# A change to a kernel

A Trainium2 kernel in raw Bass. Each change is traced through the code before it is run; then its result is given, and at the end why.

## The inputs

The reference program's inputs, by name, type and shape:

~~~text
L0_attn_x: float32 [8, 512, 512]
L0_attn_Wq: float32 [512, 2048]
L0_attn_Wk: float32 [512, 2048]
L0_attn_Wv: float32 [512, 2048]
L0_attn_Wg: float32 [512, 48]
L0_attn_Wo: float32 [2048, 512]
L0_ffn_W_r: float32 [512, 1]
L0_ffn_b_r: float32 [1]
L0_ffn_W1: float32 [512, 2048]
L0_ffn_b1: float32 [2048]
L0_ffn_W2: float32 [2048, 512]
L0_ffn_b2: float32 [512]
L0_ffn_position_ids: int32 [4, 1024]
L0_ffn_cache_position: int32 [1024]
~~~

## The kernel

This version passes the check below. Parts that the changes do not touch are left out, as marked.

~~~python
import numpy as np
import concourse.bass as bass
from concourse import mybir
from concourse.alu_op_type import AluOpType as ALU
B, N, D = 8, 512, 512
H, HD = 16, 128
BS = 64
NB = N // BS
WIN = 64
DFF = 4 * 512
KTOP = int(0.125 * 1024)
EPS = 1e-5
NEG = -1e30
P = 128
T = N // P
C = D // P
FT = DFF // P
EARLY = 4
# ... lines 19 to 27 left out
def consts():
    half = HD // 2
    inv = (np.float32(1.0) / np.float32(BASE) ** (np.arange(half, dtype=np.float32) / np.float32(half))).astype(np.float32)
    th = (np.arange(N, dtype=np.float32)[:, None] * inv[None, :]).astype(np.float32)
# ... lines 32 to 44 left out
    before = np.where(p[:, None] < p[None, :], 1.0, 0.0)
# ... lines 46 to 56 left out
class Region:
    def __init__(self, nc, at):
        self.nc, self.at = nc, at
    def __call__(self, name, shape, dt=F32):
        n = 4
        for s in shape[1:]:
            n *= s
        t = self.nc.alloc_sbuf_tensor_at(name, shape, dt, offset=self.at)
        self.at += -(-n // 32) * 32
        return t
def f32(ap):
    return ap.bitcast(F32)
def build(nc, x, wq, wk, wv, wg, wo, wr, br, w1, b1, w2, b2, rope_d, misc_d, late_d, out):
    keep = Region(nc, -(-nc.sbuf_base // 32) * 32)
    misc = keep("misc", [P, MISCW])
    gates = keep("gates", [P, H * B, 3, T])
    xt_at = keep.at
    xt_hi = keep("xt_hi", [P, B, C, N], F32R)
    xt_lo = keep("xt_lo", [P, B, C, N], F32R)
    phase = keep.at
    banks = [nc.alloc_psum_tensor(f"bank{i}", [P, 512], F32) for i in range(8)]
    o_dram = nc.dram_tensor("o_scratch", [H * B, P, N], F32, kind="Internal").ap()
# ... lines 79 to 81 left out
    qkv = Region(nc, phase)
    weights = Weights(nc, qkv, wq, wk, wv)
    phase = qkv.at
    normalise(nc, phase, banks, misc, m, gates, xt_hi, xt_lo, x, wg, misc_d, weights)
    chunks = Chunks(nc, Region(nc, xt_at), wo, o_dram)
    attend(nc, phase, banks, m, gates, xt_hi, xt_lo, weights, rope_d, o_dram, chunks)
    project_and_route(nc, xt_at, chunks, banks, m, late_d, x, wr, br, w1, b1, w2, b2, out)
class Weights:
    def __init__(self, nc, r, wq, wk, wv):
        self.nc = nc
        self.raw = [r(f"w_raw{k}", [P, C, HD]) for k in range(3)]
# ... lines 93 to 96 left out
        self.split = [nc.alloc_semaphore(f"w{k}_split") for k in range(3)]
    def load(self, sp, h):
        for k in range(3):
            if not isinstance(h, int):
                sp.wait_ge(self.split[k], h * 2)
            sp.dma_start(self.raw[k][:], self.dram[k][:, :, bass.ds(h * HD, HD)]).then_inc(self.loaded[k], 16)
    def high(self, act, h, k):
        act.wait_ge(self.loaded[k], h * 16 + 16)
        self.nc.scalar.activation(self.hi[k][:], self.raw[k][:], ACT.Copy).then_inc(self.split[k], 1)
    def low(self, eng, ops, h, k):
        eng.wait_ge(self.split[k], h * 2 + 1)
        ops.tensor_tensor(self.lo[k][:], self.raw[k][:], f32(self.hi[k][:]), ALU.subtract).then_inc(self.split[k], 1)
def normalise(nc, phase, banks, misc, m, gates, xt_hi, xt_lo, x, wg, misc_d, weights):
    r = Region(nc, phase)
    gates_v = gates[:].rearrange("p (h b) r t -> p h b r t", b=B)
    xin = r("xin", [P, 2, T, D])
    z = r("z", [P, T, D])
# ... lines 114 to 120 left out
    ge = r("ge", [P, N])
# ... lines 122 to 124 left out
    S = nc.alloc_semaphore
# ... lines 126 to 132 left out
    def steps(eng, body):
        body(0, 0, True, False, False)
        body(1, 1, True, True, False)
        with eng.Fori(1, B // 2) as pair:
            for s in range(2):
                body(pair * 2 + s, s, True, True, True)
        body(B, 0, False, True, True)
        body(B + 1, 1, False, False, True)
    with nc.Block() as block:
        @block.sync
        def _(sp):
# ... lines 144 to 151 left out
            weights.load(sp, 0)
# ... lines 153 to 158 left out
        def _(dve):
            def body(i, s, stat, split, gate):
# ... lines 161 to 170 left out
                if split:
# ... lines 172 to 205 left out
        def _(act):
            def body(i, s, stat, split, gate):
                if stat:
                    act.wait_ge(stat_step, i * NSTAT + 9)
                    nc.scalar.activation(sd[:], ve[:], ACT.Sqrt).then_inc(sd_ready, 1)
                if isinstance(i, int) and i == 0:
                    act.wait_ge(wg_loaded, 16)
                    nc.scalar.activation(wg_hi[:], wg_raw[:], ACT.Copy).then_inc(wg_split, 1)
                if split:
                    for c in range(C):
                        act.wait_ge(xt_transposed, (i - 1) * C + c + 1)
                        nc.scalar.activation(xt_hi[:, bass.ds(i - 1, 1), c, :], banks[c][:, :], ACT.Copy).then_inc(xt_hi_ready, 1)
                if gate:
                    act.wait_ge(g_projected, i - 1)
                    nc.scalar.activation(ge[:, :], banks[4][:, :], ACT.Sigmoid).then_inc(g_squashed, 1)
                if stat:
                    act.wait_ge(stat_step, i * NSTAT + NSTAT)
                    for t in range(T):
                        nc.scalar.activation(z[:, t], xin[:, s, t], ACT.Identity, bias=minus[:, t:t + 1],
                                             scale=y[:, t:t + 1]).then_inc(z_ready, 1)
            steps(act, body)
            for k in range(3):
                weights.high(act, 0, k)
        @block.tensor
        def _(pe):
            def body(i, s, stat, split, gate):
                if gate:
                    pe.wait_ge(g_squashed, i - 1)
                    if not stat:
                        pe.wait_ge(g_step, (i - 4) * NG + T)
                    for t in range(T):
                        last = nc.tensor.transpose(banks[5 + s][:, t * P:(t + 1) * P], ge[:, t * P:(t + 1) * P], m("ident"))
                    last.then_inc(g_transposed, 1)
                if stat:
                    pe.wait_ge(z_ready, i * T + T)
                    for c in range(C):
                        for t in range(T):
                            last = nc.tensor.transpose(banks[c][:, t * P:(t + 1) * P], z[:, t, c * P:(c + 1) * P], m("ident"))
                        last.then_inc(xt_transposed, 1)
                if split:
                    pe.wait_ge(xt_lo_ready, i * C)
                    for c in range(C):
                        for w, v in ((wg_hi, xt_hi), (wg_hi, xt_lo), (wg_lo, xt_hi)):
                            last = nc.tensor.matmul(banks[4][:, :], w[:, c, :], v[:, bass.ds(i - 1, 1), c, :],
                                                    start=(c == 0 and w is wg_hi and v is xt_hi), stop=(c == C - 1 and w is wg_lo))
                    last.then_inc(g_projected, 1)
# ... lines 252 to 254 left out
def attend(nc, phase, banks, m, gates, xt_hi, xt_lo, weights, rope_d, o_dram, chunks):
    r = Region(nc, phase)
    rope = r("rope", [P, 2, N])
    s_full = [r(f"s_full{k}", [P, N]) for k in range(2)]
    s_swap = [r(f"s_swap{k}", [P, N]) for k in range(2)]
    qk_hi = [r(f"qk_hi{k}", [P, N], F32R) for k in range(2)]
    qk_lo = [r(f"qk_lo{k}", [P, N], F32R) for k in range(2)]
    cosed = [r(f"cosed{k}", [P, N]) for k in range(2)]
    vt = r("vt", [P, N])
# ... lines 264 to 269 left out
    o_sb = r("o_sb", [P, N])
# ... lines 271 to 278 left out
    assert r.at <= nc.sbuf_usable_end, r.at
# ... lines 280 to 282 left out
    S = nc.alloc_semaphore
    rope_loaded = S("rope_loaded")
    w_hi, w_lo, w_split = weights.hi, weights.lo, weights.split
# ... lines 286 to 310 left out
    def steps(eng, body, start=lambda h: None, spare=lambda: None):
# ... lines 312 to 314 left out
        with eng.Fori(2, B - 1) as b:
            body(b, b, True, True, True, False)
        with eng.Fori(1, H) as h:
            body(h * B - 1, B - 1, True, True, True, h)
            start(h)
            with eng.Fori(0, B - 1) as b:
# ... lines 321 to 325 left out
    with nc.Block() as block:
        @block.sync
        def _(sp):
# ... lines 329 to 332 left out
            def body(u, b, project, score, end, split):
                if split is not False:
                    weights.load(sp, split)
                if project:
                    swap(u, 0)
                    swap(u, 1)
                if end:
                    sp.wait_ge(out_evacuated, u)
                    sp.dma_start(o_dram[bass.ds(u - 2, 1)].rearrange("o p n -> p (o n)"), o_sb[:]).then_inc(out_slot_free, 16)
            sp.dma_start(rope[:].rearrange("p a n -> p (a n)"), rope_d).then_inc(rope_loaded, 16)
            def load_chunks():
                sp.wait_ge(projected[2], H * B)
                chunks.load_first(sp, 0)
# ... lines 346 to 348 left out
        def _(pool):
# ... lines 350 to 361 left out
            def body(u, b, project, score, end, split):
                if project:
                    for k in range(2):
                        turn_cos(u, k)
                        if split is not False:
                            weights.low(pool, nc.gpsimd, split, k)
                    for part in (turn_sin, low):
                        for k in range(2):
                            part(u, k)
                    if split is not False:
                        weights.low(pool, nc.gpsimd, split, 2)
# ... lines 373 to 375 left out
            steps(pool, body, spare=lambda: chunks.low(pool, 0, 0, 1))
        @block.tensor
        def _(pe):
# ... lines 379 to 387 left out
            def body(u, b, project, score, end, split):
# ... lines 389 to 407 left out
                if end:
# ... lines 409 to 413 left out
                    for bank, js in ((6, (0,)), (7, (1,)), (4, (2, 3))):
                        at = 0
                        for j in js:
                            for t in range(j, T):
                                last = nc.tensor.transpose(banks[bank][:, at:at + P],
                                                           probs[:, E1OFF[t] + j * P:E1OFF[t] + (j + 1) * P], m("ident"))
                                at += P
# ... lines 421 to 432 left out
                if end:
                    n = 0
                    for j in range(T):
# ... lines 436 to 438 left out
                        w = N - PTQ0[j]
                        for v, p in ((v_hi, pt_hi), (v_hi, pt_lo), (v_lo, pt_hi)):
                            last = nc.tensor.matmul(banks[6][:, PTQ0[j]:N], v[:, j, :], p[:, PTOFF[j]:PTOFF[j] + w],
# ... lines 442 to 449 left out
        def _(act):
# ... lines 451 to 456 left out
            def split_weights(h, k):
                act.wait_ge(projected[k], h * B)
                weights.high(act, h, k)
            def high(u, k):
                act.wait_ge(roped[k], u + 1)
                if not (isinstance(u, int) and u == 0):
                    act.wait_ge(scores_ready, u * T)
                nc.scalar.activation(qk_hi[k][:], s_full[k][:], ACT.Copy).then_inc(hi_done[k], 1)
# ... lines 465 to 482 left out
            def body(u, b, project, score, end, split):
                for k in range(2):
                    if project:
                        evacuate(u, k)
                    if split is not False:
                        split_weights(split, k)
                if end:
                    for g in range(3):
                        pt_high(u, g)
                if score:
                    for t in (3, 2):
                        exp_of_row(u, t)
                        exp_of_window(u, t)
                if project:
                    high(u, 0)
                    if score:
                        act.wait_ge(v_transposed, u)
                    evacuate(u, 2)
                if score:
                    exp_of_row(u, 1)
                    exp_of_window(u, 1)
                if end:
                    act.wait_ge(out_ready, u - 1)
                    act.wait_ge(out_slot_free, (u - 2) * 16 + 16)
                    nc.scalar.activation(o_sb[:], banks[6][:, :], ACT.Copy).then_inc(out_evacuated, 1)
                if project:
                    high(u, 1)
                if score:
                    act.wait_ge(cmp_step, (u - 1) * NC + 3)
                    nc.scalar.activation(sc, sc, ACT.Exp).then_inc(exp_cmp, 1)
                    exp_of_row(u, 0)
                    exp_of_window(u, 0)
                    act.wait_ge(v_transposed, u)
                    nc.scalar.activation(v_hi[:].rearrange("p t d -> p (t d)"), banks[7][:, :], ACT.Copy).then_inc(v_hi_done, 1)
                if split is not False:
                    split_weights(split, 2)
            steps(act, body, spare=lambda: chunks.high_first(act, 0))
        @block.vector
        def _(dve):
# ... lines 522 to 541 left out
            def mix(t, part, to):
                b0, b1 = part
                nb = b1 - b0
                e = banks[t][:, b0 * BS:b1 * BS].rearrange("p (n s) -> p n s", s=BS)
                return nc.vector.scalar_tensor_tensor(out=to.rearrange("p (n s) -> p n s", s=BS), in0=e, scalar=coef[:, 1, t:t + 1],
                                                      in1=cb[:, t, b0:b1].rearrange("p (n o) -> p n o", o=1).to_broadcast([P, nb, BS]),
# ... lines 548 to 560 left out
            def body(u, b, project, score, end, split):
# ... lines 562 to 613 left out
            nc.vector.memset(f32(pt_lo[:, PTOFF[3]:PTOFF[3] + P]), 0.0).then_inc(zeros_set, 1)
            nc.vector.memset(sc, 0.0).then_inc(zeros_set, 1)
            nc.vector.tensor_copy(ident_h[:], m("ident")).then_inc(zeros_set, 1)
            nc.vector.tensor_copy(causal_h[:], m("causal")).then_inc(zeros_set, 1)
            dve.wait_ge(zeros_set, 5)
            steps(dve, body, spare=lambda: chunks.low_wo(dve, 0))
class Chunks:
    def __init__(self, nc, r, wo, o_dram):
        self.nc = nc
# ... lines 623 to 631 stand in the diff
        self.wo_v = wo.rearrange("(k g p) d -> k p g d", p=P, g=self.G)
        S = nc.alloc_semaphore
        self.raw_loaded = [S("raw_loaded0"), S("raw_loaded1")]
        self.hi_split, self.lo_split, self.chunk_used = S("hi_split"), S("lo_split"), S("chunk_used")
        self.wo_hi_split, self.wo_lo_split = S("wo_hi_split"), S("wo_lo_split")
    def load_first(self, sp, k):
        if k:
            sp.wait_ge(self.wo_lo_split, k)
        sp.dma_start(self.o_raw[0][:], self.wo_v[k]).then_inc(self.raw_loaded[0], 16)
        if k:
            sp.wait_ge(self.lo_split, k)
        sp.dma_start(self.o_raw[1][:], self.o_v[:, k * self.G:(k + 1) * self.G, 0, :]).then_inc(self.raw_loaded[1], 16)
    def high_first(self, act, k):
        act.wait_ge(self.raw_loaded[0], k * 16 + 16)
        self.nc.scalar.activation(self.wo_hi[:, k * self.G:(k + 1) * self.G, :], self.o_raw[0][:], ACT.Copy).then_inc(self.wo_hi_split, 1)
        act.wait_ge(self.raw_loaded[1], k * 16 + 16)
        if k >= 2:
            act.wait_ge(self.chunk_used, k + 1)
        self.nc.scalar.activation(self.o_hi[k % 2][:], self.o_raw[1][:], ACT.Copy).then_inc(self.hi_split, 1)
    def low_wo(self, dve, k):
        dve.wait_ge(self.wo_hi_split, k + 1)
        self.nc.vector.tensor_tensor(self.wo_lo[:, k * self.G:(k + 1) * self.G, :], self.o_raw[0][:],
                                     f32(self.wo_hi[:, k * self.G:(k + 1) * self.G, :]), ALU.subtract).then_inc(self.wo_lo_split, 1)
    def low(self, pool, b, k, slot):
        pool.wait_ge(self.hi_split, b * self.K + k + 1)
        self.nc.gpsimd.tensor_tensor(self.o_lo[k % 2][:], self.o_raw[slot][:], f32(self.o_hi[k % 2][:]),
                                     ALU.subtract).then_inc(self.lo_split, 1)
def project_and_route(nc, at, chunks, banks, m, late_d, x, wr, br, w1, b1, w2, b2, out):
    r = Region(nc, chunks.end)
    zsel_hi = r("zsel_hi", [P, C, B * P], F32R)
    zsel_lo = r("zsel_lo", [P, C, B * P], F32R)
    place = r("place", [P, B, N], F32R)
    weight = r("weight", [P, B, T])
    base_dram = nc.dram_tensor("base_scratch", [B, P, T, D], F32, kind="Internal").ap()
    G, K, wo_hi, wo_lo = chunks.G, chunks.K, chunks.wo_hi, chunks.wo_lo
    o_raw, o_hi, o_lo, o_v = chunks.o_raw, chunks.o_hi, chunks.o_lo, chunks.o_v
    raw_loaded, hi_split, lo_split, chunk_used = chunks.raw_loaded, chunks.hi_split, chunks.lo_split, chunks.chunk_used
    wo_lo_split = chunks.wo_lo_split
    xin = r("xin2", [P, T, D])
    x1 = r("x1", [P, T, D])
    z2 = r("z2", [P, T, D])
    wr_all = r("wr_all", [P, D])
    late = r("late", [P, 3 * P])
    before, slots, ones = (late[:, k * P:(k + 1) * P] for k in range(3))
    junk = r("junk", [P, D])
    diag = r("diag", [P, N])
# ... lines 678 to 681 left out
    wraw, wcol, count, sel, unsel, selcum, slot_sb = (r(k, [P, T]) for k in ("wraw", "wcol", "count", "sel", "unsel", "selcum", "slot_sb"))
    assert r.at <= nc.sbuf_usable_end, r.at
    S = nc.alloc_semaphore
    small_loaded = S("small_loaded")
    x_loaded, acc_ready, x1_ready = S("x2_loaded"), S("acc_ready"), S("x1_ready")
    step, sd_ready, z2_ready = S("route_step"), S("sd2_ready"), S("z2_ready")
    diag_ready, row_ready, sel_ready, slot_ready = S("diag_ready"), S("row_ready"), S("sel_ready"), S("slot_ready")
    onehot_ready, zsel_ready, place_ready = S("onehot_ready"), S("zsel_ready"), S("place_ready")
    zsel_hi_done, zsel_lo_done, place_done = S("zsel_hi_done"), S("zsel_lo_done"), S("place_done")
# ... lines 691 to 704 stand in the diff
            def load_o(b, k):
                sp.wait_ge(lo_split, b * K + k - 1)
                sp.dma_start(o_raw[k % 2][:], o_v[:, k * G:(k + 1) * G, bass.ds(b, 1), :].rearrange("p g o n -> p (g o) n"))\
                    .then_inc(raw_loaded[k % 2], 16)
            def load_x(b):
                sp.wait_ge(x1_ready, b * T + 1)
# ... lines 711 to 722 stand in the diff
            for k in range(1, K):
                chunks.load_first(sp, k)
                if k == 1:
                    sp.dma_start(wr_all[:], wr.rearrange("d o -> o d").to_broadcast([P, D])).then_inc(small_loaded, 16)
                    sp.dma_start(late[:], late_d).then_inc(small_loaded, 16)
                    sp.dma_start(br_all[:], br.rearrange("(o d) -> o d", o=1).to_broadcast([P, 1])).then_inc(small_loaded, 16)
# ... lines 729 to 734 stand in the diff
        def _(act):
            def high(b, k):
                act.wait_ge(raw_loaded[k % 2], b * 32 + (k // 2) * 16 + 48)
                act.wait_ge(chunk_used, b * K + k + 1)
# ... lines 739 to 755 stand in the diff
                                     ACT.Copy).then_inc(zsel_hi_done, 1)
                act.wait_ge(place_ready, b + 1)
                nc.scalar.activation(place[:, bass.ds(b, 1), :], banks[7][:, :], ACT.Copy).then_inc(place_done, 1)
# ... lines 759 to 764 stand in the diff
        def _(pool):
            nc.gpsimd.memset(y[:], 0.0).then_inc(chunk_used, 1)
            nc.gpsimd.memset(yy[:], 0.0).then_inc(chunk_used, 1)
            nc.gpsimd.memset(sd[:], 0.0).then_inc(x1_ready, 1)
            nc.gpsimd.memset(ve[:], 0.0).then_inc(base_stored, 16)
            for k in range(1, K):
                chunks.low(pool, 0, k, 1)
            with pool.Fori(0, B - 1) as b:
                for k in range(K):
                    chunks.low(pool, b + 1, k, k % 2)
            first, rest = ex_gpsimd(pool)
            for f in range(EARLY):
                first(f)
# ... lines 778 to 788 stand in the diff
                    for g in range(G):
                        for o, w in ((o_hi, wo_hi), (o_hi, wo_lo), (o_lo, wo_hi)):
                            last = nc.tensor.matmul(banks[t][:, :], o[k % 2][:, g, t * P:(t + 1) * P], w[:, k * G + g, :],
                                                    start=(k == 0 and n == 0), stop=(k == K - 1 and n == 3 * G - 1))
# ... lines 793 to 818 stand in the diff
                        last = nc.tensor.matmul(banks[6][:, c * P:(c + 1) * P], z2[:, t, c * P:(c + 1) * P], onehot[:, t, :],
                                                start=(t == 0), stop=(t == T - 1))
                last.then_inc(zsel_ready, 1)
                for t in range(T):
# ... lines 823 to 831 stand in the diff
            batches(pe, body)
            rest()
        @block.vector
        def _(dve):
            v = nc.vector
            def body(b, more):
                at = [0]
                def after():
                    dve.wait_ge(step, b * NS + at[0])
                def did(ins):
                    ins.then_inc(step, 1)
                    at[0] += 1
                dve.wait_ge(x_loaded, b * 16 + 16)
                dve.wait_ge(base_stored, b * 16 + 16)
                for t in range(T):
                    if t < T - 1:
                        dve.wait_ge(acc_ready, b * (T - 1) + t + 1)
                    else:
                        dve.wait_ge(chunk_used, b * K + K + 2)
                    v.tensor_tensor(x1[:, t], xin[:, t], banks[t][:, :], ALU.add).then_inc(x1_ready, 1)
                for t in range(T):
                    dve.wait_ge(x1_ready, b * T + t + 2)
                    did(v.bn_stats(stats[:, t], x1[:, t]))
                after()
                v.memset(yy[:], 0.0)
                for t in range(T):
# ... lines 858 to 863 stand in the diff
                did(v.tensor_tensor(yy[:], y[:], y[:], ALU.mult))
                after()
                did(v.tensor_tensor(yy[:], yy[:], ve[:], ALU.mult))
                after()
                did(v.tensor_scalar(yy[:], yy[:], -0.5, 1.5, ALU.mult, ALU.add))
                after()
                did(v.tensor_tensor(y[:], yy[:], y[:], ALU.mult))
# ... lines 871 to 876 stand in the diff
                    after()
# ... lines 878 to 892 stand in the diff
                    did(v.tensor_scalar(junk[:], banks[4 if more else 6][:, :], wcol[:, t:t + 1], None, ALU.is_ge, ALU.add,
                                        accum_out=count[:, t:t + 1]))
                after()
                did(v.tensor_scalar(sel[:], count[:], float(KTOP), None, ALU.is_lt))
                after()
                did(v.tensor_copy(selcum[:, 1:2], sel[:, 0:1]))
                v.tensor_scalar(unsel[:], sel[:], -1.0, 1.0, ALU.mult, ALU.add).then_inc(step, 1)
                at[0] += 1
                after()
                did(v.tensor_tensor(selcum[:, 2:3], selcum[:, 1:2], sel[:, 1:2], ALU.add))
# ... lines 903 to 909 stand in the diff
                dve.wait_ge(slot_ready, b + 1)
                did(v.tensor_copy(slot_sb[:], banks[5 if more else 6][:, 0:T]))
                after()
# ... lines 913 to 920 stand in the diff
                assert at[0] == NS, (at[0], NS)
            v.memset(selcum[:], 0.0)
            for k in range(1, K):
                chunks.low_wo(dve, k)
# ... lines 925 to 947 stand in the diff
    bias_loaded = S("bias_loaded")
    w_loaded = [S("w12_loaded0"), S("w12_loaded1")]
    w1_hi_done, w1_lo_done, w2_hi_done, w2_lo_done = S("w1_hi_done"), S("w1_lo_done"), S("w2_hi_done"), S("w2_lo_done")
    hid_ready, gelu_done, hid_hi_done, hid_lo_done = S("hid_ready"), S("gelu_done"), S("hid_hi_done"), S("hid_lo_done")
    step_done, ffacc_ready, ff_ready = S("step_done"), S("ffacc_ready"), S("ff_ready")
    ff_hi_done, ff_lo_done = S("ff_hi_done"), S("ff_lo_done")
    spread_ready, final_ready = S("spread_ready"), S("final_ready")
    base_loaded = [S(f"base_loaded{s}") for s in range(NBASE)]
    stored = [S(f"stored{s}") for s in range(NBASE)]
    def spread_bank(n):
# ... lines 958 to 969 stand in the diff
            body(FT // 2 - 1, s, FT - 2 + s, False, s == 1)
    def sync(sp):
        def load(pair, s, f, first, last):
            if isinstance(pair, int) and pair % (FT // 2) == 0:
                return
            load_ahead(pair, s, f)
        def load_ahead(pair, s, f):
            if not (isinstance(pair, int) and pair == 0):
                sp.wait_ge(w1_lo_done, pair * 2 + s - 1)
                sp.wait_ge(w2_lo_done, pair * 2 + s - 1)
            sp.dma_start(w1_raw[s][:].rearrange("p (c f) -> p c f", c=C), w1_v[:, :, bass.ds(f * P, P)]).then_inc(w_loaded[s], 16)
            sp.dma_start(w2_raw[s][:], w2_v[bass.ds(f, 1)].rearrange("o p d -> p (o d)")).then_inc(w_loaded[s], 16)
        def load_base(n):
# ... lines 983 to 985 left out
            if t == 0:
                sp.wait_ge(base_stored, 16 * (b + 2))
            sp.dma_start(base[b % NBASE][:, t], base_dram[b, :, t]).then_inc(base_loaded[b % NBASE], 16)
        def store(n):
            b, t = divmod(n, T)
            sp.wait_ge(final_ready, n + 1)
            sp.dma_start(out[b, t * P:(t + 1) * P, :], base[b % NBASE][:, t]).then_inc(stored[b % NBASE], 16)
        def load_and_store(pair, s, f, first, last):
            load(pair, s, f, first, last)
            if f >= 3:
                store(f - 3)
            for n in [f + T] if f < FT // 2 else [2 * f - FT // 2 + T, 2 * f - FT // 2 + T + 1]:
                if n < (B - 2) * T:
# ... lines 999 to 1005 stand in the diff
                        sp.dma_start(b1_sb[:], b1).then_inc(bias_loaded, 16)
# ... lines 1007 to 1013 stand in the diff
                load_base(n)
            tiles(sp, 1, load_and_store)
            for n in range((B - 2) * T, (B - 1) * T):
                load_base(n)
            for n in range(FT - 3, FT):
                store(n)
            for n in range((B - 1) * T, B * T):
                load_base(n)
            for n in range(FT, B * T):
# ... lines 1023 to 1026 left out
    def gpsimd(pool):
        def low(pair, s, f, first, last):
            for raw, hi, lo, hi_done, lo_done in ((w1_raw, w1_hi, w1_lo, w1_hi_done, w1_lo_done),
                                                  (w2_raw, w2_hi, w2_lo, w2_hi_done, w2_lo_done)):
                pool.wait_ge(hi_done, pair * 2 + s + 1)
                nc.gpsimd.tensor_tensor(lo[s][:], raw[s][:], f32(hi[s][:]), ALU.subtract).then_inc(lo_done, 1)
        def rest():
            for g in range(NG):
                tiles(pool, g, low)
        return lambda f: early(f, low), rest
    def scalar(act):
        def high(which, pair, s):
            raw, hi, done = ((w1_raw, w1_hi, w1_hi_done), (w2_raw, w2_hi, w2_hi_done))[which]
            act.wait_ge(w_loaded[s], pair * 32 + 32)
            if not (isinstance(pair, int) and pair == 0):
                act.wait_ge((hid_ready, step_done)[which], pair * 2 + s - 1)
            nc.scalar.activation(hi[s][:], raw[s][:], ACT.Copy).then_inc(done, 1)
        def body(pair, s, f, first, last):
            nxt = (pair + s, 1 - s)
            end = last and pair == B * P * FT // (GB * P) // 2 - 1
            if not end:
                high(0, *nxt)
            act.wait_ge(hid_ready, pair * 2 + s + 1)
            nc.scalar.activation(hid[s][:], banks[4 + s][:, :], ACT.Gelu_apprx_tanh, bias=b1_sb[:, bass.ds(f, 1)]).then_inc(gelu_done, 1)
            act.wait_ge(gelu_done, pair * 2 + s + 1)
            nc.scalar.activation(hid_hi[s][:], hid[s][:], ACT.Copy).then_inc(hid_hi_done, 1)
            if not end:
                high(1, *nxt)
        def split_rows(g):
            for q in range(GB):
                act.wait_ge(ff_ready, g * GB + q + 1)
                nc.scalar.activation(ff_hi[:, q], ff[:, q], ACT.Copy).then_inc(ff_hi_done, 1)
        def body_and_rows(pair, s, f, first, last):
            body(pair, s, f, first, last)
            if first:
# ... lines 1062 to 1070 stand in the diff
            tiles(act, 0, body)
            tiles(act, 1, body_and_rows)
            split_rows(1)
        return first, rest
    def tensor(pe):
        def hidden(g, pair, s):
            pe.wait_ge(w1_lo_done, pair * 2 + s + 1)
            k = 0
            for c in range(C):
                for w, z in ((w1_hi, zsel_hi), (w1_hi, zsel_lo), (w1_lo, zsel_hi)):
                    last = nc.tensor.matmul(banks[4 + s][:, :], w[s][:, c * P:(c + 1) * P], z[:, c, g * GB * P:(g + 1) * GB * P],
# ... lines 1082 to 1084 left out
        def spread(b, t):
            n = b * T + t
            pe.wait_ge(ff_lo_done, b + 1)
            if n >= 2:
                pe.wait_ge(final_ready, n - (T - 1) if n >= GB * T + T else min(n - 1, GB * T))
            for k, v in enumerate((ff_hi, ff_lo)):
                last = nc.tensor.matmul(banks[spread_bank(n)][:, :], place[:, b, t * P:(t + 1) * P], v[:, b % GB],
                                        start=(k == 0), stop=(k == 1))
            last.then_inc(spread_ready, 1)
        def step(g, pair, s, f, first, last):
            if not last:
                hidden(g, pair + s, 1 - s)
            elif g + 1 < NG:
                pe.wait_ge(zsel_lo_done, B)
                pe.wait_ge(place_done, B)
                hidden(g + 1, pair + s, 1 - s)
            if g:
                for n in range(f - 1 if f else 0, f + 1 if last else f):
                    spread((g - 1) * GB + n // T, n % T)
                if first:
                    pe.wait_ge(ff_ready, g * GB)
            pe.wait_ge(w2_lo_done, pair * 2 + s + 1)
            pe.wait_ge(hid_lo_done, pair * 2 + s + 1)
            for q in range(GB):
                for k, (h, w) in enumerate(((hid_hi, w2_hi), (hid_hi, w2_lo), (hid_lo, w2_hi))):
                    ins = nc.tensor.matmul(banks[q][:, :], h[s][:, q * P:(q + 1) * P], w[s][:],
                                           start=(first and k == 0), stop=(last and k == 2))
                if last and q < GB - 1:
                    ins.then_inc(ffacc_ready, 1)
            ins.then_inc(step_done, 1)
        def first(f):
            if f == 0:
                pe.wait_ge(zsel_lo_done, GB)
                hidden(0, 0, 0)
            early(f, lambda *at: step(0, *at))
        def rest():
            tiles(pe, 0, lambda *at: step(0, *at))
            tiles(pe, 1, lambda *at: step(1, *at))
            for b in range(GB, B):
# ... lines 1124 to 1126 left out
    def vector(dve):
        def low(pair, s, f, first, last):
            dve.wait_ge(hid_hi_done, pair * 2 + s + 1)
            nc.vector.tensor_tensor(hid_lo[s][:], hid[s][:], f32(hid_hi[s][:]), ALU.subtract).then_inc(hid_lo_done, 1)
        def rows(g):
            for q in range(GB):
                if q < GB - 1:
                    dve.wait_ge(ffacc_ready, g * (GB - 1) + q + 1)
                else:
                    dve.wait_ge(step_done, (g + 1) * FT)
                nc.vector.tensor_tensor(ff[:, q], banks[q][:, :], b2_all[:], ALU.add).then_inc(ff_ready, 1)
        def low_rows(g, q):
            dve.wait_ge(ff_hi_done, g * GB + q + 1)
            nc.vector.tensor_tensor(ff_lo[:, q], ff[:, q], f32(ff_hi[:, q]), ALU.subtract).then_inc(ff_lo_done, 1)
        def final(b, t):
# ... lines 1142 to 1145 left out
            nc.vector.scalar_tensor_tensor(out=base[b % NBASE][:, t], in0=banks[spread_bank(n)][:, :], scalar=weight[:, b, t:t + 1],
                                           in1=base[b % NBASE][:, t], op0=ALU.mult, op1=ALU.add).then_inc(final_ready, 1)
        def low_and_final(pair, s, f, first, last):
            low(pair, s, f, first, last)
            if first:
                for q in range(GB):
# ... lines 1152 to 1154 left out
        def rest():
            dve.wait_ge(bias_loaded, 32)
            tiles(dve, 0, low)
            rows(0)
            tiles(dve, 1, low_and_final)
            rows(1)
            low_rows(1, 0)
            for q in range(GB):
                if q + 1 < GB:
                    low_rows(1, q + 1)
                for t in range(T):
                    final(GB + q, t)
# ... lines 1167 to 1170 left out
def given(inputs):
    a = {n: np.ascontiguousarray(inputs[n]) for n in _INS}
    a["L0_ffn_b1"] = np.ascontiguousarray(a["L0_ffn_b1"].reshape(FT, P).T)
    a["rope"], a["misc"], a["late"] = consts()
    return a
def kernel(**inputs):
# ... lines 1177 to 1183 left out
    out = nc.dram_tensor("out", (B, N, D), F32, kind="ExternalOutput").ap()
# ... lines 1185 to 1187 left out
~~~

## The check

Each version is built for the chip and then run in the instruction-level simulator with its race detector on. The run must end, and the outputs must be finite and agree with the reference within bounds. A version can fail by a data race, a semaphore race, a deadlock, NaN or inf, wrong values, a read of memory that it has not written, or a refusal by the build. The simulator fills memory that was never written with NaN and refuses most reads of bytes that still belong to an earlier tile.

## Change 1, to the kernel above

~~~diff
--- before.py
+++ after.py
@@ -623,9 +623,14 @@
         self.G = 4
         self.K = H // self.G
         self.wo_hi, self.wo_lo = r("wo_hi", [P, H, D], F32R), r("wo_lo", [P, H, D], F32R)
-        self.o_raw = [r(f"o_raw{s}", [P, self.G, N]) for s in range(2)]
+        self.raw_at, self.split_at = [0, 0], [0, 0]
+        self.o_raw = [None, None]
+        for s in range(2):
+            self.raw_at[s] = r.at
+            self.o_raw[s] = r(f"o_raw{s}", [P, self.G, N])
         self.o_hi, self.o_lo = [None, None], [None, None]
         for s in range(2):
+            self.split_at[s] = r.at
             self.o_hi[s], self.o_lo[s] = r(f"o_hi{s}", [P, self.G, N], F32R), r(f"o_lo{s}", [P, self.G, N], F32R)
         self.end = r.at
         self.o_v = o_dram.rearrange("(h b) p n -> p h b n", b=B)
@@ -691,14 +696,20 @@
     base_ready, base_stored = S("base_ready"), S("base_stored")
     NS = 4 + 4 + 1 + 5 + T + 1 + 1 + T + 1 + 3 + 1
     def batches(eng, body):
-        with eng.Fori(0, B - 1) as b:
+        with eng.Fori(0, B - 2) as b:
             body(b, True)
+        body(B - 2, "next")
         body(B - 1, False)
     def wait_used(eng):
         eng.wait_ge(chunk_used, B * K + 2)
+    def wait_raw_free(eng):
+        eng.wait_ge(lo_split, B * K - 1)
+    def wait_split_free(eng):
+        eng.wait_ge(chunk_used, B * K + 1)
     ex_sync, ex_gpsimd, ex_scalar, ex_tensor, ex_vector = experts(
-        nc, at, banks, zsel_hi, zsel_lo, place, weight, base_dram, (wait_used, zsel_lo_done, place_done, base_stored),
-        w1, b1, w2, b2, out)
+        nc, at, chunks, r, banks, zsel_hi, zsel_lo, place, weight, base_dram,
+        (wait_used, wait_raw_free, wait_split_free, zsel_lo_done, place_done, base_stored), w1, b1, w2, b2, out)
+    assert r.at <= nc.sbuf_usable_end, r.at
     with nc.Block() as block:
         @block.sync
         def _(sp):
@@ -711,12 +722,14 @@
                 sp.dma_start(xin[:], x[bass.ds(b, 1)].rearrange("o (t p) d -> p (o t) d", p=P)).then_inc(x_loaded, 16)
             def body(b, more):
                 if more:
-                    for k in range(K):
+                    for k in range(1, K):
                         load_o(b + 1, k)
                         if k == 1:
                             load_x(b + 1)
+                    if more != "next":
+                        load_o(b + 2, 0)
                 else:
-                    for f in range(EARLY):
+                    for f in range(EARLY + 2):
                         first(f)
                 sp.wait_ge(base_ready, b * T + T)
                 sp.dma_start(base_dram[bass.ds(b, 1)].rearrange("o p t d -> p (o t) d"), x1[:]).then_inc(base_stored, 16)
@@ -729,6 +742,7 @@
             sp.wait_ge(wo_lo_split, K)
             load_x(0)
             first, rest = ex_sync(sp)
+            load_o(1, 0)
             batches(sp, body)
             rest()
         @block.scalar
@@ -739,17 +753,20 @@
                 nc.scalar.activation(o_hi[k % 2][:], o_raw[k % 2][:], ACT.Copy).then_inc(hi_split, 1)
             def body(b, more):
                 if more:
-                    high(b + 1, 0)
                     high(b + 1, 1)
                 else:
-                    first(-1)
+                    first(0)
                 act.wait_ge(step, b * NS + 9)
                 nc.scalar.activation(sd[:], ve[:], ACT.Sqrt).then_inc(sd_ready, 1)
                 if more:
                     high(b + 1, 2)
                     high(b + 1, 3)
+                    if more == "next":
+                        first(-1)
+                    else:
+                        high(b + 2, 0)
                 else:
-                    for f in range(EARLY):
+                    for f in range(1, EARLY):
                         first(f)
                 act.wait_ge(zsel_ready, b + 1)
                 nc.scalar.activation(zsel_hi[:, :, bass.ds(b * P, P)], banks[6][:, :].rearrange("p (c s) -> p c s", c=C),
@@ -759,6 +776,7 @@
             for k in range(1, K):
                 chunks.high_first(act, k)
             first, rest = ex_scalar(act)
+            high(1, 0)
             batches(act, body)
             rest()
         @block.gpsimd
@@ -778,11 +796,12 @@
             rest()
         @block.tensor
         def _(pe):
-            def chunk(b, k, first=False):
-                pe.wait_ge(lo_split, b * K + k + 1)
+            def chunk(b, k, first=False, rows=range(T)):
+                if rows[0] == 0:
+                    pe.wait_ge(lo_split, b * K + k + 1)
                 if first:
                     pe.wait_ge(wo_lo_split, k + 1)
-                for t in range(T):
+                for t in rows:
                     if k == 0 and not first:
                         pe.wait_ge(x1_ready, b * T + (t - 2))
                     n = 0
@@ -793,26 +812,29 @@
                             n += 1
                     if k == K - 1 and t < T - 1:
                         last.then_inc(acc_ready, 1)
-                last.then_inc(chunk_used, 1)
+                if rows[-1] == T - 1:
+                    last.then_inc(chunk_used, 1)
             def body(b, more):
                 if more:
                     chunk(b + 1, 0)
+                    chunk(b + 1, 1)
                 else:
                     pe.wait_ge(x1_ready, B * T + 1)
                     first(0)
+                    first(1)
                 pe.wait_ge(diag_ready, b * T + T)
                 nc.tensor.matmul(banks[4 if more else 6][:, :], ones, diag[:], start=True, stop=True).then_inc(row_ready, 1)
                 if more:
-                    chunk(b + 1, 1)
+                    chunk(b + 1, 2)
                 else:
-                    first(1)
+                    first(2)
                 pe.wait_ge(sel_ready, b + 1)
                 nc.tensor.matmul(banks[5 if more else 6][:, 0:T], before, sel[:], start=True, stop=False)
                 nc.tensor.matmul(banks[5 if more else 6][:, 0:T], ones, selcum[:], start=False, stop=True).then_inc(slot_ready, 1)
                 if more:
-                    chunk(b + 1, 2)
+                    chunk(b + 1, 3, rows=range(0, T // 2))
                 else:
-                    first(2)
+                    first(3)
                 pe.wait_ge(onehot_ready, b * T + T)
                 for c in range(C):
                     for t in range(T):
@@ -823,9 +845,7 @@
                     last = nc.tensor.transpose(banks[7][:, t * P:(t + 1) * P], onehot[:, t, :], m("ident"))
                 last.then_inc(place_ready, 1)
                 if more:
-                    chunk(b + 1, 3)
-                else:
-                    first(3)
+                    chunk(b + 1, 3, rows=range(T // 2, T))
             for k in range(K):
                 chunk(0, k, first=True)
             first, rest = ex_tensor(pe)
@@ -858,6 +878,8 @@
                     did(v.bn_aggr(mv[:, t], stats[:, t]))
                 after()
                 did(v.tensor_scalar(ve[:], mv[:, :, 1], EPS, None, ALU.add))
+                if not more:
+                    first(0)
                 dve.wait_ge(sd_ready, b + 1)
                 did(v.reciprocal(y[:], sd[:]))
                 after()
@@ -871,6 +893,8 @@
                 after()
                 for t in range(T):
                     v.tensor_scalar(z2[:, t], x1[:, t], mv[:, t, 0:1], y[:, t:t + 1], ALU.subtract, ALU.mult).then_inc(z2_ready, 1)
+                if not more:
+                    first(1)
                 dve.wait_ge(small_loaded, 48)
                 for t in range(T):
                     dve.wait_ge(z2_ready, b * T + t + 1)
@@ -878,15 +902,13 @@
                     did(v.tensor_tensor_reduce(out=junk[:], in0=z2[:, t], in1=wr_all[:], scale=1.0, scalar=0.0,
                                                op0=ALU.mult, op1=ALU.add, accum_out=wraw[:, t:t + 1]))
                 after()
-                if not more:
-                    first(0)
                 did(v.tensor_scalar(wcol[:], wraw[:], br_all[:, 0:1], None, ALU.add))
                 did(v.tensor_scalar(weight[:, bass.ds(b, 1), :], wraw[:].rearrange("p (o t) -> p o t", o=1), br_all[:, 0:1], None, ALU.add))
                 after()
                 for t in range(T):
                     v.tensor_scalar(diag[:, t * P:(t + 1) * P], m("ident"), wcol[:, t:t + 1], None, ALU.mult).then_inc(diag_ready, 1)
                 if not more:
-                    first(1)
+                    first(2)
                 dve.wait_ge(row_ready, b + 1)
                 for t in range(T):
                     after()
@@ -903,7 +925,7 @@
                 after()
                 v.tensor_tensor(selcum[:, 3:4], selcum[:, 2:3], sel[:, 2:3], ALU.add).then_inc(sel_ready, 1)
                 if not more:
-                    first(2)
+                    first(3)
                 for t in range(T):
                     v.scalar_tensor_tensor(out=x1[:, t], in0=z2[:, t], scalar=unsel[:, t:t + 1], in1=x1[:, t],
                                            op0=ALU.mult, op1=ALU.add).then_inc(base_ready, 1)
@@ -913,8 +935,6 @@
                 for t in range(T):
                     v.tensor_scalar(onehot[:, t], slots, slot_sb[:, t:t + 1], sel[:, t:t + 1],
                                     ALU.is_equal, ALU.mult).then_inc(onehot_ready, 1)
-                if not more:
-                    first(3)
                 dve.wait_ge(zsel_hi_done, b + 1)
                 v.tensor_tensor(zsel_lo[:, :, bass.ds(b * P, P)], banks[6][:, :].rearrange("p (c s) -> p c s", c=C),
                                 f32(zsel_hi[:, :, bass.ds(b * P, P)]), ALU.subtract).then_inc(zsel_lo_done, 1)
@@ -925,23 +945,25 @@
             first, rest = ex_vector(dve)
             batches(dve, body)
             rest()
-def experts(nc, at, banks, zsel_hi, zsel_lo, place, weight, base_dram, routed, w1, b1, w2, b2, out):
-    wait_used, zsel_lo_done, place_done, base_stored = routed
+def experts(nc, at, chunks, tail, banks, zsel_hi, zsel_lo, place, weight, base_dram, routed, w1, b1, w2, b2, out):
+    wait_used, wait_raw_free, wait_split_free, zsel_lo_done, place_done, base_stored = routed
     r = Region(nc, at)
+    raw, split, apart = Region(nc, chunks.raw_at[0]), Region(nc, chunks.split_at[0]), Region(nc, chunks.raw_at[1])
     GB = 4
     NG = B // GB
-    w1_raw, w2_raw = ([r(f"{n}{s}", [P, 512]) for s in range(2)] for n in ("w1_raw", "w2_raw"))
-    w1_hi, w1_lo, w2_hi, w2_lo = ([r(f"{n}{s}", [P, 512], F32R) for s in range(2)] for n in ("w1_hi", "w1_lo", "w2_hi", "w2_lo"))
-    b1_sb = r("b1_sb", [P, FT])
-    b2_all = r("b2_all", [P, D])
+    w1_raw, w2_raw = ([raw(f"{n}{s}", [P, 512]) for s in range(2)] for n in ("w1_raw", "w2_raw"))
+    w1_hi, w1_lo, w2_hi, w2_lo = ([split(f"{n}{s}", [P, 512], F32R) for s in range(2)] for n in ("w1_hi", "w1_lo", "w2_hi", "w2_lo"))
+    assert raw.at <= chunks.raw_at[1] and split.at <= chunks.split_at[1]
+    b1_sb = tail("b1_sb", [P, FT])
+    b2_all = tail("b2_all", [P, D])
     hid = [r(f"hid{s}", [P, GB * P]) for s in range(2)]
     hid_hi = [r(f"hid_hi{s}", [P, GB * P], F32R) for s in range(2)]
-    hid_lo = [r(f"hid_lo{s}", [P, GB * P], F32R) for s in range(2)]
+    hid_lo = [apart(f"hid_lo{s}", [P, GB * P], F32R) for s in range(2)]
     ff = r("ff", [P, GB, D])
     ff_hi, ff_lo = r("ff_hi", [P, GB, D], F32R), r("ff_lo", [P, GB, D], F32R)
     NBASE = 4
     base = [r(f"base{s}", [P, T, D]) for s in range(NBASE)]
-    assert r.at <= nc.sbuf_usable_end, r.at
+    assert r.at <= chunks.raw_at[0] and apart.at <= chunks.split_at[0]
     w1_v = w1.rearrange("(c p) f -> p c f", p=P)
     w2_v = w2.rearrange("(f p) d -> f p d", p=P)
     S = nc.alloc_semaphore
@@ -958,12 +980,12 @@
         return 6 + n % 2 if n < GB * T else 4 + n % T
     def early(f, body):
         body(f // 2, f % 2, f, f == 0, False)
-    def tiles(eng, g, body):
+    def tiles(eng, g, body, begun=EARLY):
         if g:
             for f in range(FT):
                 body(g * FT // 2 + f // 2, f % 2, f, f == 0, f == FT - 1)
             return
-        with eng.Fori(EARLY // 2, FT // 2 - 1) as pair:
+        with eng.Fori(begun // 2, FT // 2 - 1) as pair:
             for s in range(2):
                 body(pair, s, pair * 2 + s, False, False)
         for s in range(2):
@@ -999,7 +1021,7 @@
                     load_base(n)
         def first(f):
             if f == 0:
-                wait_used(sp)
+                wait_raw_free(sp)
                 for s in range(2):
                     load_ahead(0, s, s)
                     if s == 0:
@@ -1007,7 +1029,8 @@
                         sp.dma_start(b2_all[:], b2.rearrange("(o d) -> o d", o=1).to_broadcast([P, D])).then_inc(bias_loaded, 16)
             early(f, load)
         def rest():
-            tiles(sp, 0, load)
+            wait_used(sp)
+            tiles(sp, 0, load, begun=EARLY + 2)
             for s in range(2):
                 load_ahead(FT // 2, s, s)
             for n in range(T):
@@ -1062,9 +1085,10 @@
                 split_rows(0)
         def first(f):
             if f < 0:
-                act.wait_ge(bias_loaded, 32)
+                wait_split_free(act)
                 high(0, 0, 0)
                 high(1, 0, 0)
+                act.wait_ge(bias_loaded, 32)
             else:
                 early(f, body)
         def rest():
~~~

### Trace

1. Hunks in order.
- Chunks: records `raw_at[s]`, `split_at[s]`; the allocation order is unchanged.
- `batches`: loop to B-2, then "next", then False. New `wait_raw_free` (lo_split ≥ 31) and `wait_split_free` (chunk_used ≥ 33). `experts` gains `chunks` and `r`.
- SP: `load_o(b+2,0)` moves one body earlier, and `first` runs for 6 values.
- - ACT: `high(b+2,0)` moves into the previous body, before its `zsel_ready` wait, `first(-1)` to body 6, `first(0)` before the last Sqrt.
- PE: chunk(b+1,1) moves before the row matmul, chunk 2 before slot, and chunk 3 is split by rows around the zsel/place transposes.
- DVE: `first(0..3)` move earlier.
- Experts: weight buffers over o_raw0 and o_hi0/o_lo0, hid_lo over o_raw1, biases in the tail; SP `tiles` starts at pair 3.

2. Space. o_raw[0] holds 4·512·4 = 8192 bytes, and four raw weight tiles of 2048 make 8192. The split area is o_hi0 + o_lo0 = 16384, and eight tiles make 16384. hid_lo needs 4096 inside o_raw1's 8192. The main region holds hid 4096, hid_hi 4096, ff/ff_hi/ff_lo 24576, base 32768: 65536 together. `raw_at[0]` is xt_at + 2·16·512·4 = xt_at + 65536, since both start at xt_at. The assert uses `<=`, so equality is accepted.

3. The tail grows by 64 + 2048 bytes. The printed part is 114688 (chunks) + 49280 (zsel, place, weight) + 32256 (xin2 to diag), then onehot and small tiles, about 198.7 KB, plus gates 6144 below. MISCW and lines 678 to 681 are not printed, so the total cannot be formed. With roughly 208 KiB (212992) usable, several KB remain for misc; no refusal follows.

4. raw_loaded[0] for early o loads. Four `load_first` give 64. `load_o(1,0)` makes 80, and high(1,0) waits 32+48 = 80. A middle one, (3,2): 64+64+32 = 160, wait 96+16+48 = 160. Is o_raw[0] free for `load_o(1,0)`? Its last content is wo chunk 3, and SP has passed `wait_ge(wo_lo_split, K)`. For `load_o(b+2,0)` the wait is lo_split ≥ (b+2)·4−1, exactly low(b+1,2), which itself follows high(b+1,2). Only one load per semaphore is in flight.

5. o_hi[0] in high(b+2,0): chunk_used ≥ (b+2)·4+1. Chunk (b+1,2) brings the count to 2+(b+1)·4+3, the same number. On PE that chunk stands before the zsel transposes, so ACT waiting there before `zsel_ready` makes no cycle. high(b+1,3) needs chunk(b+1,1), now even earlier. high(b+1,1) needs chunk(b,3), the end of PE body b-1, whose transposes need only DVE's onehot work.

6. Could PE's chunk(b+1,1) before the row matmul lock? It needs high(b+1,1), which ACT does before its wait for step 9. Its raw load comes from SP body b after base_ready(b-1), which DVE reaches before body b. load_x(b+1) needs x1(b), which needs chunk(b,3). All of these are earlier work.

7. Split chunk 3. Rows 0,1 increment acc_ready at t=0,1; rows 2,3 increment it at t=2, and chunk_used at t=3. That is three and one per batch, as DVE counts (`b*(T-1)+t+1`, `b*K+K+2`). Each row has its own bank, and the transposes use banks 6 and 7, so `start` on bank 6 clears none of the open groups' bits: the Trainium skill's PSUM page limits that clearing to the written bank. The second half skips the lo_split wait, but PE already passed it for the first half.

8. Weights over live buffers. SP first(0) waits lo_split ≥ 31: counts run b·4+k+1, so 31 is low(7,2), the last user of o_raw[0]. ACT first(-1) waits chunk_used ≥ 33 = 2+28+3, chunk(7,2), the last reader of o_hi[0]/o_lo[0]. Pool's w1_lo/w2_lo follow hi_done. Chunk (7,3) uses slot 1 only.

9. hid_lo over o_raw[1]: readers are high(7,3) and low(7,3). DVE waits `hid_hi_done`; that copy follows gelu, which follows hid_ready, which follows PE's lo_split ≥ 32 for chunk(7,3). hid and hid_hi lie over wo: hid_ready comes after PE chunk(7,3) in program order, and the skill's TensorE page says matmuls complete in that order. base loads stand behind `wait_used(sp)` in rest.

10. ACT in body 6 waits for w_loaded[0] ≥ 32 and bias_loaded 32, both issued by SP in body 7. SP must pass base_ready(6). DVE reaches it with sd_ready(6), row_ready(6) and its own sel work; ACT issued Sqrt(6) before, and row(6) needs only chunks (7,0),(7,1). No cycle.

11. Last body. ACT first(0): w1 hi of f=1, then hid_ready ≥ 1. PE needs x1_ready ≥ 33 and w1_lo_done ≥ 1. DVE x1(7) needs base_stored ≥ 128, SP's store of batch 6, issued before first(0). Gelu 0 precedes Sqrt; DVE's ve (step 9) precedes its first(0). Each side is ready before it blocks.

12. first(1): PE hidden(2) needs w1_lo_done 3, so load f=2 (SP wait 1) and ACT's high after Sqrt; DVE's hid_lo 2 stands after z2. PE does this before diag_ready, and DVE does it before diag, so they agree. first(2): DVE stands before row_ready but needs only hid_hi 3, from hidden(2). PE's row matmul precedes its first(2). first(3): DVE after sel_ready, needing hidden(3) from PE first(2), before PE's sel wait. PE's hidden(4) needs w1_lo_done 5: Pool's rest starts at pair 2, ACT first(3) makes the high, and SP load f=4 waited only 3.

13. SP f=5 waits lo_done ≥ 4: Pool low(3), whose w2 high is in ACT first(2). Then base_ready(7), with no dependence back. Rest starts at pair 3, f=6, waiting 5: no load is missed or repeated.

14. Banks: hidden uses 4,5 while batch 7 uses 6,7; step uses 0 to 3 after x1_ready 33. DVE's batch 6 reads of 4,5 precede its x1(7).

15. Weighed: all counts match their exact last users, and no cycle appears. The riskiest new access is ACT writing w1_hi/w2_hi over o_hi0/o_lo0 during chunk(7,3), closed by `eng.wait_ge(chunk_used, B * K + 1)`. What remains is the unprinted space total with 2112 more bytes. The forecast is a pass.

Verdict before the run: it passes the check (chance of passing: 85 in 100).

### Result

The version passed the check. It also gave the right result on a Trainium2 chip.

## Why change 1 passed

A near version deadlocked:

~~~text
DeadlockException: Deadlock detected!
simulate(): machine quiescent with 42 timeline(s) still parked — deadlock:
  core 0 I-3136: parked on SemWait { wait: SyncWait { sync_type: semaphore, id: 185, ant_name: Some("base_ready"), wait_mode: sem_ge_imm, wait_value: Some(32), wait_reg: None }, receive_overhead_ns: 0 }
  core 0 I-3497: parked on SemWait { wait: SyncWait { sync_type: semaphore, id: 188, ant_name: Some("w12_loaded0"), wait_mode: sem_ge_imm, wait_value: Some(96), wait_reg: None }, receive_overhead_ns: 4 }
[cut]
~~~

From that version to this one:

~~~diff
--- before.py
+++ after.py
@@ -730,5 +730,5 @@
                         load_o(b + 2, 0)
                 else:
-                    for f in range(EARLY):
+                    for f in range(EARLY + 2):
                         first(f)
                 sp.wait_ge(base_ready, b * T + T)
@@ -981,10 +981,10 @@
     def early(f, body):
         body(f // 2, f % 2, f, f == 0, False)
-    def tiles(eng, g, body):
+    def tiles(eng, g, body, begun=EARLY):
         if g:
             for f in range(FT):
                 body(g * FT // 2 + f // 2, f % 2, f, f == 0, f == FT - 1)
             return
-        with eng.Fori(EARLY // 2, FT // 2 - 1) as pair:
+        with eng.Fori(begun // 2, FT // 2 - 1) as pair:
             for s in range(2):
                 body(pair, s, pair * 2 + s, False, False)
@@ -1031,5 +1031,5 @@
         def rest():
             wait_used(sp)
-            tiles(sp, 0, load)
+            tiles(sp, 0, load, begun=EARLY + 2)
             for s in range(2):
                 load_ahead(FT // 2, s, s)
~~~

The easiest place to break is the last batch. SP issues `first(f)` and then stops at `sp.wait_ge(base_ready, b * T + T)`, which is 32 for b = 7. DVE reaches those base rows only after its `first(3)`, which needs `hid_hi_done` 4.

ACT makes that value in its own `first(3)`, but `body` begins with `high(0, *nxt)`. With pair 1, s 1, `nxt` is (2, 0), so ACT first waits for `w_loaded[0]` ≥ 2·32 + 32 = 96. That is the load of f = 4.

`for f in range(EARLY + 2)` issues f = 4 and f = 5 before SP's wait. They need low counts 3 and 4, both of which arrive without `base_ready` 32. `begun=EARLY + 2` then starts SP's loop at pair 3, so no load is repeated or missed.

The near version stopped at f = 3 and left f = 4 to `rest()`. Its message shows `base_ready` 32 and `w12_loaded0` 96 parked. The first is likely SP and the second likely ACT, since the message names no engines. The rule comes from the code: a load that another engine needs before it can release SP's next wait must be issued before that wait.

The trace in hindsight. Steps 12 and 13 decided it: SP issues f = 4 after low count 3 and f = 5 after 4, both before `base_ready` 32. Step 12 tied f = 4 only to "PE's hidden(4)" and left out the nearer link: ACT's `first(3)` waits for `w12_loaded0` 96 before its Gelu, so DVE's `first(3)` hangs on that load. Step 15 ranked the overlaid o_hi0/o_lo0 bytes as riskiest, while the near run broke on issue order. Step 3 rested on left-out sizes (MISCW and small tiles); the build settles that space doubt.

To carry over. When early steps of a software-pipelined loop move ahead of a wait, count how far the consumer prefetches (here ACT's `nxt`, one tile on) and check that the loading queue issues that tile before any wait of its own whose release needs that consumer (here `base_ready` 32).
